# Eight looked-up tables instead of six: staging of the raw tables, buffer sharing in SBUF, and table splitting spread over the first tile

A Trainium2 kernel in raw Bass, reviewed for correctness before it was run.

## The reference

~~~python
import numpy as np
import jax
import jax.numpy as jnp
def _softmax(x, axis=-1):
    return jax.nn.softmax(x, axis=axis)
def _gelu(x):
    return jax.nn.gelu(x, approximate=True)
def _silu(x):
    return jax.nn.silu(x)
def _sigmoid(x):
    return jax.nn.sigmoid(x)
def _layernorm(x, axis=-1, eps=1e-05):
    m = jnp.mean(x, axis=axis, keepdims=True)
    v = jnp.var(x, axis=axis, keepdims=True)
    return (x - m) / jnp.sqrt(v + eps)
def _scatter_add(tgt, idx, src, axis=0):
    return tgt.at[idx].add(src)
def _segment_sum(src, seg, n):
    return jax.ops.segment_sum(src, seg, n)
kernel_name = 'mk_dlrm_tower_d1_rec_r8_e22437'
def setup_inputs(seed: int=0):
    np.random.seed(seed)
    _w = jnp.asarray
    def _rec_inputs():
        import jax
        import jax.numpy as jnp
        _tk = jax.random.key(seed)
        ids = jnp.stack([jax.random.randint(jax.random.fold_in(_tk, 200 + f), (2048,), 0, v, jnp.int32) for f, v in enumerate([12500, 12500, 1250, 125000, 12500, 12500, 1250, 12500, 1000, 1000, 1000, 1000, 12500, 1250, 12500, 1000, 1000, 1000, 1000, 1000, 12500, 12500, 1250, 1000, 1000, 1000])], axis=1)
        tbl_0 = 0.05 * jax.random.normal(jax.random.fold_in(_tk, 500 + 0), (12500, 128), jnp.float32)
        tbl_1 = 0.05 * jax.random.normal(jax.random.fold_in(_tk, 500 + 1), (12500, 128), jnp.float32)
        tbl_2 = 0.05 * jax.random.normal(jax.random.fold_in(_tk, 500 + 2), (1250, 128), jnp.float32)
        tbl_3 = 0.05 * jax.random.normal(jax.random.fold_in(_tk, 500 + 3), (125000, 128), jnp.float32)
        tbl_4 = 0.05 * jax.random.normal(jax.random.fold_in(_tk, 500 + 4), (12500, 128), jnp.float32)
        tbl_5 = 0.05 * jax.random.normal(jax.random.fold_in(_tk, 500 + 5), (12500, 128), jnp.float32)
        tbl_6 = 0.05 * jax.random.normal(jax.random.fold_in(_tk, 500 + 6), (1250, 128), jnp.float32)
        tbl_7 = 0.05 * jax.random.normal(jax.random.fold_in(_tk, 500 + 7), (12500, 128), jnp.float32)
        tbl_8 = 0.05 * jax.random.normal(jax.random.fold_in(_tk, 500 + 8), (1000, 128), jnp.float32)
        tbl_9 = 0.05 * jax.random.normal(jax.random.fold_in(_tk, 500 + 9), (1000, 128), jnp.float32)
        tbl_10 = 0.05 * jax.random.normal(jax.random.fold_in(_tk, 500 + 10), (1000, 128), jnp.float32)
        tbl_11 = 0.05 * jax.random.normal(jax.random.fold_in(_tk, 500 + 11), (1000, 128), jnp.float32)
        tbl_12 = 0.05 * jax.random.normal(jax.random.fold_in(_tk, 500 + 12), (12500, 128), jnp.float32)
        tbl_13 = 0.05 * jax.random.normal(jax.random.fold_in(_tk, 500 + 13), (1250, 128), jnp.float32)
        tbl_14 = 0.05 * jax.random.normal(jax.random.fold_in(_tk, 500 + 14), (12500, 128), jnp.float32)
        tbl_15 = 0.05 * jax.random.normal(jax.random.fold_in(_tk, 500 + 15), (1000, 128), jnp.float32)
        tbl_16 = 0.05 * jax.random.normal(jax.random.fold_in(_tk, 500 + 16), (1000, 128), jnp.float32)
        tbl_17 = 0.05 * jax.random.normal(jax.random.fold_in(_tk, 500 + 17), (1000, 128), jnp.float32)
        tbl_18 = 0.05 * jax.random.normal(jax.random.fold_in(_tk, 500 + 18), (1000, 128), jnp.float32)
        tbl_19 = 0.05 * jax.random.normal(jax.random.fold_in(_tk, 500 + 19), (1000, 128), jnp.float32)
        tbl_20 = 0.05 * jax.random.normal(jax.random.fold_in(_tk, 500 + 20), (12500, 128), jnp.float32)
        tbl_21 = 0.05 * jax.random.normal(jax.random.fold_in(_tk, 500 + 21), (12500, 128), jnp.float32)
        tbl_22 = 0.05 * jax.random.normal(jax.random.fold_in(_tk, 500 + 22), (1250, 128), jnp.float32)
        tbl_23 = 0.05 * jax.random.normal(jax.random.fold_in(_tk, 500 + 23), (1000, 128), jnp.float32)
        tbl_24 = 0.05 * jax.random.normal(jax.random.fold_in(_tk, 500 + 24), (1000, 128), jnp.float32)
        tbl_25 = 0.05 * jax.random.normal(jax.random.fold_in(_tk, 500 + 25), (1000, 128), jnp.float32)
        _rk = jax.random.fold_in(_tk, 7)
        r_dense_features = -0.000520686 + 1.00062 * jax.random.normal(jax.random.fold_in(_rk, 101), (2048, 128), jnp.float32)
        W_top1 = 0.0405887 * jax.random.normal(jax.random.fold_in(_tk, 801), (607, 512), jnp.float32)
        W_top2 = 0.0441942 * jax.random.normal(jax.random.fold_in(_tk, 802), (512, 256), jnp.float32)
        W_top3 = 0.0625 * jax.random.normal(jax.random.fold_in(_tk, 803), (256, 1), jnp.float32)
        b_top1 = jnp.zeros((512,), jnp.float32)
        b_top2 = jnp.zeros((256,), jnp.float32)
        return (r_dense_features, ids, tbl_0, tbl_1, tbl_2, tbl_3, tbl_4, tbl_5, tbl_6, tbl_7, tbl_8, tbl_9, tbl_10, tbl_11, tbl_12, tbl_13, tbl_14, tbl_15, tbl_16, tbl_17, tbl_18, tbl_19, tbl_20, tbl_21, tbl_22, tbl_23, tbl_24, tbl_25, W_top1, b_top1, W_top2, b_top2, W_top3)
    r_dense_features, ids, tbl_0, tbl_1, tbl_2, tbl_3, tbl_4, tbl_5, tbl_6, tbl_7, tbl_8, tbl_9, tbl_10, tbl_11, tbl_12, tbl_13, tbl_14, tbl_15, tbl_16, tbl_17, tbl_18, tbl_19, tbl_20, tbl_21, tbl_22, tbl_23, tbl_24, tbl_25, W_top1, b_top1, W_top2, b_top2, W_top3 = _rec_inputs()
    def _L0_rec_setup():
        import jax, jax.numpy as jnp
        import numpy as np
        F = 26
        N = F + 1
        _TRIU_I, _TRIU_J = np.triu_indices(N, k=1)
        key = jax.random.key(seed)
        k1, k2 = jax.random.split(key)
        B, D = (2048, 128)
        dense_features = jax.random.normal(k1, (B, D), dtype=jnp.float32)
        sparse_features = jax.random.normal(k2, (B, F, D), dtype=jnp.float32)
        return {'dense_features': dense_features, 'sparse_features': sparse_features}
    _L0_rec_all = _L0_rec_setup()
    _L0_rec_in = {k: v for k, v in _L0_rec_all.items() if k in ()}
    del _L0_rec_all
    return {'r_dense_features': r_dense_features, 'ids': ids, 'tbl_0': tbl_0, 'tbl_1': tbl_1, 'tbl_2': tbl_2, 'tbl_3': tbl_3, 'tbl_4': tbl_4, 'tbl_5': tbl_5, 'tbl_6': tbl_6, 'tbl_7': tbl_7, 'tbl_8': tbl_8, 'tbl_9': tbl_9, 'tbl_10': tbl_10, 'tbl_11': tbl_11, 'tbl_12': tbl_12, 'tbl_13': tbl_13, 'tbl_14': tbl_14, 'tbl_15': tbl_15, 'tbl_16': tbl_16, 'tbl_17': tbl_17, 'tbl_18': tbl_18, 'tbl_19': tbl_19, 'tbl_20': tbl_20, 'tbl_21': tbl_21, 'tbl_22': tbl_22, 'tbl_23': tbl_23, 'tbl_24': tbl_24, 'tbl_25': tbl_25, 'W_top1': W_top1, 'b_top1': b_top1, 'W_top2': W_top2, 'b_top2': b_top2, 'W_top3': W_top3}
def reference(r_dense_features, ids, tbl_0, tbl_1, tbl_2, tbl_3, tbl_4, tbl_5, tbl_6, tbl_7, tbl_8, tbl_9, tbl_10, tbl_11, tbl_12, tbl_13, tbl_14, tbl_15, tbl_16, tbl_17, tbl_18, tbl_19, tbl_20, tbl_21, tbl_22, tbl_23, tbl_24, tbl_25, W_top1, b_top1, W_top2, b_top2, W_top3):
    import jax
    import jax.numpy as jnp
    def _L0_rec_ref(dense_features, sparse_features):
        import jax, jax.numpy as jnp
        import numpy as np
        F = 26
        N = F + 1
        _TRIU_I, _TRIU_J = np.triu_indices(N, k=1)
        combined = jnp.concatenate([dense_features[:, None, :], sparse_features], axis=1)
        interactions = jnp.einsum('bnd,bmd->bnm', combined, combined)
        interactions_flat = interactions[:, _TRIU_I, _TRIU_J]
        return jnp.concatenate([dense_features, interactions_flat], axis=1)
    e = jnp.stack([tbl_0[ids[:, 0]], tbl_1[ids[:, 1]], tbl_2[ids[:, 2]], tbl_3[ids[:, 3]], tbl_4[ids[:, 4]], tbl_5[ids[:, 5]], tbl_6[ids[:, 6]], tbl_7[ids[:, 7]], tbl_8[ids[:, 8]], tbl_9[ids[:, 9]], tbl_10[ids[:, 10]], tbl_11[ids[:, 11]], tbl_12[ids[:, 12]], tbl_13[ids[:, 13]], tbl_14[ids[:, 14]], tbl_15[ids[:, 15]], tbl_16[ids[:, 16]], tbl_17[ids[:, 17]], tbl_18[ids[:, 18]], tbl_19[ids[:, 19]], tbl_20[ids[:, 20]], tbl_21[ids[:, 21]], tbl_22[ids[:, 22]], tbl_23[ids[:, 23]], tbl_24[ids[:, 24]], tbl_25[ids[:, 25]]], axis=1)
    z = _L0_rec_ref(r_dense_features, e)
    z = z.reshape(z.shape[0], -1)
    h = jnp.concatenate([z, r_dense_features], axis=1)
    h = jnp.maximum(h @ W_top1 + b_top1, 0.0)
    h = jnp.maximum(h @ W_top2 + b_top2, 0.0)
    y = h @ W_top3
    return y
_drawn_inputs = setup_inputs
def setup_inputs(seed=0):
    import zlib
    import numpy as np
    out = dict(_drawn_inputs(seed))
    spreads = {'b_top1': (0.0, 0.1), 'b_top2': (0.0, 0.1)}
    factors = {}
    for name, (base, spread) in spreads.items():
        noise = np.random.default_rng([zlib.crc32(name.encode()), seed]).standard_normal(out[name].shape)
        drawn = base * np.exp(spread * noise) if base else spread * noise
        out[name] = jnp.asarray(drawn.astype(out[name].dtype))
    for name, factor in factors.items():
        out[name] = (out[name] * factor).astype(out[name].dtype)
    return out
~~~

## The kernel before

This version passed the check below.

~~~python
import numpy as np
import concourse.bass as bass
from concourse import mybir
from contextlib import ExitStack
P = 128
D = 128
TABLES = 26
FEATURES = TABLES + 1
SLOT = 28
LOOKED = [8, 9, 10, 11, 15, 16]
GATHERED = [k for k in range(TABLES) if k not in LOOKED]
LOOKS = len(LOOKED)
PARTS = 8
GROUP_OF = 4
GROUPS = -(-len(GATHERED) // GROUP_OF)
STEPS = 2
IN_QUADRANT = P // STEPS // 4
SHIFTS = (FEATURES - 1) // 2
CHUNK_I = 9
CHUNKS = FEATURES // CHUNK_I
CHUNK_ROWS = CHUNK_I * SHIFTS
BANK = 512
H1 = 512
H2 = 256
L1 = H1 // P
L2 = H2 // P
def tables_of(group):
    return GATHERED[group * GROUP_OF:(group + 1) * GROUP_OF]
def runs_of(group):
    runs = []
    for n, k in enumerate(tables_of(group)):
        if runs and runs[-1][1] + runs[-1][2] == k:
            runs[-1][2] += 1
        else:
            runs.append([n, k, 1])
    return runs
def looks_after(group):
    return [r for r in range(LOOKS) if 1 + r * (GROUPS - 1) // LOOKS == group]
def build(nc, dense_t, ids, ids_t, tables, w1_dense, w1_pairs, b1, w2, b2, w3, y):
    fp32, fp32r, int32 = mybir.dt.float32, mybir.dt.float32r, mybir.dt.int32
    ALU = mybir.AluOpType
    ACT = mybir.ActivationFunctionType
    batch = ids.shape[0]
    tiles = batch // P
    assert batch % (2 * P) == 0 and tiles >= 6
    look_rows = tables[LOOKED[0]].shape[0] // PARTS
    assert all(tables[k].shape[0] == look_rows * PARTS for k in LOOKED)
    assert look_rows <= P and look_rows * PARTS <= 4096
    ctx = ExitStack()
    with ctx:
        def sbuf(name, shape, dt=fp32):
            return ctx.enter_context(nc.sbuf_tensor(name, shape, dt))
        def psum(name, shape):
            return ctx.enter_context(nc.psum_tensor(name, shape, fp32))
        def sem(name):
            return ctx.enter_context(nc.semaphore(name))
        rows = [sbuf(f"rows{u}", [P, len(GATHERED), D]) for u in range(2)]
        index = [sbuf(f"index{u}", [P, TABLES], int32) for u in range(2)]
        turned = sbuf("turned", [D, 2, P, SLOT])
        grams = [sbuf(f"grams{u}", [P, FEATURES, P]) for u in range(2)]
        pairs = [sbuf(f"pairs{u}", [P, CHUNKS, P]) for u in range(2)]
        hidden1 = sbuf("hidden1", [P, L1, P])
        hidden2 = sbuf("hidden2", [P, L2, P])
        y_row = sbuf("y_row", [1, batch])
        dense_sb = sbuf("dense_sb", [D, batch])
        identity = sbuf("identity", [P, P])
        look_ids_int = sbuf("look_ids_int", [LOOKS, batch], int32)
        look_ids = sbuf("look_ids", [P, batch], fp32r)
        spreader_made = sbuf("spreader_made", [P, LOOKS, P])
        spreader = sbuf("spreader", [P, LOOKS, P], fp32r)
        row_number_int = sbuf("row_number_int", [P, PARTS], int32)
        row_number = sbuf("row_number", [P, PARTS])
        table_high = sbuf("table_high", [P, LOOKS, PARTS, D], fp32r)
        table_low = sbuf("table_low", [P, LOOKS, PARTS, D], fp32r)
        match = [sbuf(f"match{b}", [P, PARTS, 2 * P], fp32r) for b in range(2)]
        w1_dense_two = sbuf("w1_dense_two", [D, 2, H1])
        w1_dense_sum = sbuf("w1_dense_sum", [D, H1])
        w1_pairs_sb = sbuf("w1_pairs_sb", [CHUNK_ROWS, CHUNKS, H1])
        w2_sb = sbuf("w2_sb", [P, L1, H2])
        w3_sb = sbuf("w3_sb", [P, L2])
        b1_sb = sbuf("b1_sb", [P, L1])
        b2_sb = sbuf("b2_sb", [P, L2])
        scratch = [nc.dram_tensor(f"scratch{u}", (FEATURES, FEATURES + SHIFTS, P), fp32).ap() for u in range(2)]
        def raw_table(n):
            flat = grams[n % 2][0:look_rows].rearrange("p j s -> p (j s)")
            at = n // 2 * PARTS * D
            assert at + PARTS * D <= FEATURES * P
            return flat[:, at:at + PARTS * D]
        turn_ps = [psum(f"turn_ps{b}", [P, BANK]) for b in range(2)]
        gram_ps = [psum(f"gram_ps{b}", [P, BANK]) for b in range(2)]
        layer1_ps = psum("layer1_ps", [P, L1, P])
        layer23_ps = psum("layer23_ps", [P, BANK // P, P])
        layer2_ps = layer23_ps[:, 0:L2, :]
        layer3_ps = layer23_ps[0:1, L2, :]
        spread_ps = psum("spread_ps", [P, BANK])
        look_ps = psum("look_ps", [P, BANK])
        index_in = [sem(f"index_in{u}") for u in range(2)]
        look_ids_in = sem("look_ids_in")
        raw_tables_in = sem("raw_tables_in")
        dense_in = sem("dense_in")
        weights_in = sem("weights_in")
        gathered = [[sem(f"gathered{u}_{g}") for g in range(GROUPS)] for u in range(2)]
        tiles_opened = sem("tiles_opened")
        zeroed = sem("zeroed")
        identity_made = sem("identity_made")
        look_constants_made = sem("look_constants_made")
        look_constants_ready = sem("look_constants_ready")
        look_ids_zero = sem("look_ids_zero")
        look_ids_ready = sem("look_ids_ready")
        tables_high = sem("tables_high")
        tables_split = sem("tables_split")
        weights_summed = sem("weights_summed")
        turn_done = [sem(f"turn_done{u}") for u in range(2)]
        turned_dve = sem("turned_dve")
        turned_act = sem("turned_act")
        spread_done = sem("spread_done")
        match_ready = sem("match_ready")
        look_done = sem("look_done")
        looked = sem("looked")
        gram_done = sem("gram_done")
        grams_dve = sem("grams_dve")
        grams_act = sem("grams_act")
        scratch_in = [sem(f"scratch_in{u}") for u in range(2)]
        pairs_in = [sem(f"pairs_in{u}") for u in range(2)]
        layer1_done = sem("layer1_done")
        hidden1_ready = sem("hidden1_ready")
        layer2_done = sem("layer2_done")
        hidden2_ready = sem("hidden2_ready")
        layer3_done = sem("layer3_done")
        y_copied = sem("y_copied")
        y_stored = sem("y_stored")
        WRITES, READS = 2 * 16, CHUNKS * 16
        def after(eng, sem, count):
            if not isinstance(count, int) or count > 0:
                eng.wait_ge(sem, count)
        def bank_of(u, group):
            return (GROUPS * u + group) % 2
        def groups_in_bank(bank, m, u, group):
            return GROUPS * m + (GROUPS * u + group + 1 - bank) // 2
        block = ctx.enter_context(nc.Block())
        @block.sync
        def _(sp):
            def known(value):
                return value if isinstance(value, int) else sp.snap(sp.to_reg(value))
            def load_index(m, u):
                first = known((2 * m + u) * P)
                after(sp, turn_done[u], known(GROUPS * m))
                sp.dma_start(index[u][:], ids[bass.ds(first, P), :]).then_inc(index_in[u], 16)
            def repack(m, u):
                t = 2 * m + u
                copied, reads, writes, layer1s = (
                    known(v) for v in (STEPS * (t + 1), READS * m, WRITES * (m + 1), t - 1))
                sp.wait_ge(grams_dve, copied)
                sp.wait_ge(grams_act, copied)
                after(sp, pairs_in[u], reads)
                sp.dma_start(scratch[u][:, 0:FEATURES, :], grams[u][0:FEATURES]).then_inc(scratch_in[u], 16)
                sp.dma_start(scratch[u][:, FEATURES:, :],
                             grams[u][0:FEATURES, 0:SHIFTS, :]).then_inc(scratch_in[u], 16)
                sp.wait_ge(scratch_in[u], writes)
                after(sp, layer1_done, layer1s)
                width = FEATURES + SHIFTS
                for c in range(CHUNKS):
                    first = c * CHUNK_I * (width + 1) + 1
                    skewed = bass.AP(scratch[u].tensor, first * P, [[(width + 1) * P, CHUNK_I], [P, SHIFTS], [1, P]])
                    sp.dma_start(pairs[u][0:CHUNK_ROWS, c, :], skewed).then_inc(pairs_in[u], 16)
            load_index(0, 0)
            load_index(0, 1)
            for n, k in enumerate(LOOKED):
                sp.dma_start(look_ids_int[n:n + 1, :], ids_t[k:k + 1, :]).then_inc(look_ids_in, 16)
            for n, k in enumerate(LOOKED):
                sp.dma_start(raw_table(n), tables[k].rearrange("(p c) d -> p (c d)", c=PARTS)).then_inc(
                    raw_tables_in, 16)
            sp.dma_start(dense_sb[:], dense_t).then_inc(dense_in, 16)
            sp.dma_start(w1_dense_two[:], w1_dense).then_inc(weights_in, 16)
            sp.dma_start(w1_pairs_sb[:], w1_pairs).then_inc(weights_in, 16)
            sp.dma_start(b1_sb[:], b1).then_inc(weights_in, 16)
            sp.dma_start(w2_sb[:], w2).then_inc(weights_in, 16)
            sp.dma_start(b2_sb[:], b2).then_inc(weights_in, 16)
            sp.dma_start(w3_sb[:], w3).then_inc(weights_in, 16)
            for u in range(2):
                load_index(1, u)
                repack(0, u)
            with sp.Fori(2, tiles // 2) as m:
                for u in range(2):
                    load_index(m, u)
                    repack(m - 1, u)
            for u in range(2):
                repack(tiles // 2 - 1, u)
            sp.wait_ge(y_copied, tiles + 1)
            sp.dma_start(y, y_row[:]).then_inc(y_stored, 16)
            sp.wait_ge(y_stored, 16)
        @block.gpsimd
        def _(pool):
            def gather_tile(m, u):
                after(pool, turn_done[u], GROUPS * m)
                pool.wait_ge(index_in[u], 16 * (m + 1))
                pool.sem_inc(tiles_opened, 1)
                for group in range(GROUPS):
                    for n, k in enumerate(tables_of(group)):
                        pool.indirect_dma_start(
                            out=rows[u][:, group * GROUP_OF + n, :], out_offset=None, in_=tables[k],
                            in_offset=bass.IndirectOffsetOnAxis(ap=index[u][:, k:k + 1], axis=0),
                        ).then_inc(gathered[u][group], 16)
            nc.gpsimd.memset(identity[:], 0.0).then_inc(zeroed, 1)
            nc.gpsimd.memset(spreader_made[:], 0.0).then_inc(zeroed, 1)
            pool.wait_ge(zeroed, 2)
            nc.gpsimd.affine_select(out=identity[:], in_=identity[:], compare_op=ALU.not_equal, fill=1.0,
                                    base=0, pattern=[[-1, P]], channel_multiplier=1).then_inc(identity_made, 1)
            nc.gpsimd.affine_select(out=spreader_made[:], in_=spreader_made[:], compare_op=ALU.not_equal,
                                    fill=1.0, base=0, pattern=[[-1, LOOKS], [0, P]],
                                    channel_multiplier=1).then_inc(look_constants_made, 1)
            nc.gpsimd.iota(row_number_int[:], pattern=[[1, PARTS]], base=0,
                           channel_multiplier=PARTS).then_inc(look_constants_made, 1)
            gather_tile(0, 0)
            gather_tile(0, 1)
            with pool.Fori(1, tiles // 2) as m:
                gather_tile(m, 0)
                gather_tile(m, 1)
        @block.tensor
        def _(pe):
            def turn(m, u, group):
                bank = bank_of(u, group)
                after(pe, (turned_dve, turned_act)[bank], groups_in_bank(bank, m, u, group))
                ks = tables_of(group)
                pe.wait_ge(gathered[u][group], 16 * len(ks) * (m + 1))
                for n in range(len(ks)):
                    last = nc.tensor.transpose(turn_ps[bank][:, n * P:(n + 1) * P],
                                               rows[u][:, group * GROUP_OF + n, :], identity[:])
                last.then_inc(turn_done[u], 1)
            def spread(m, r):
                after(pe, match_ready, LOOKS * m + r)
                nc.tensor.matmul(spread_ps[:, 0:2 * P], spreader[:, r, :], look_ids[:, bass.ts(m, 2 * P)],
                                 start=True, stop=True).then_inc(spread_done, 1)
            def look(m, r):
                if r + 1 < LOOKS:
                    spread(m, r + 1)
                pe.wait_ge(match_ready, LOOKS * m + r + 1)
                after(pe, looked, LOOKS * m + r)
                for c in range(PARTS):
                    for part in (table_high, table_low):
                        last = nc.tensor.matmul(look_ps[:, 0:2 * P], part[0:look_rows, r, c, :],
                                                match[r % 2][0:look_rows, c, :],
                                                start=(c == 0 and part is table_high),
                                                stop=(c == PARTS - 1 and part is table_low))
                last.then_inc(look_done, 1)
            def gram(m, u, step):
                t = 2 * m + u
                if step == 0:
                    pe.wait_ge(turned_dve, groups_in_bank(0, m, u, GROUPS))
                    pe.wait_ge(turned_act, groups_in_bank(1, m, u, GROUPS))
                    pe.wait_ge(looked, LOOKS * (m + 1))
                after(pe, grams_dve, STEPS * t + step - 1)
                after(pe, grams_act, STEPS * t + step - 1)
                for s in range(4):
                    for x in range(IN_QUADRANT):
                        of_sample = turned[:, u, (step * 4 + s) * IN_QUADRANT + x, 0:FEATURES]
                        last = nc.tensor.matmul(
                            gram_ps[step][s * 32:s * 32 + FEATURES, x * FEATURES:(x + 1) * FEATURES],
                            of_sample, of_sample, start=True, stop=True)
                last.then_inc(gram_done, 1)
            def layer1(m, u):
                pe.wait_ge(pairs_in[u], READS * (m + 1))
                for o in range(L1):
                    nc.tensor.matmul(layer1_ps[:, o, :], w1_dense_sum[:, o * P:(o + 1) * P],
                                     dense_sb[:, bass.ts(2 * m + u, P)], start=True, stop=False)
                    for c in range(CHUNKS):
                        last = nc.tensor.matmul(layer1_ps[:, o, :], w1_pairs_sb[:, c, o * P:(o + 1) * P],
                                                pairs[u][0:CHUNK_ROWS, c, :],
                                                start=False, stop=(c == CHUNKS - 1))
                last.then_inc(layer1_done, 1)
            def layer2(m, u):
                t = 2 * m + u
                pe.wait_ge(hidden1_ready, t + 1)
                pe.wait_ge(y_copied, t + 1)
                for o in range(L2):
                    for c in range(L1):
                        last = nc.tensor.matmul(layer2_ps[:, o, :], w2_sb[:, c, o * P:(o + 1) * P],
                                                hidden1[:, c, :], start=(c == 0), stop=(c == L1 - 1))
                last.then_inc(layer2_done, 1)
            def layer3(m, u):
                pe.wait_ge(hidden2_ready, 2 * m + u + 1)
                for c in range(L2):
                    last = nc.tensor.matmul(layer3_ps, w3_sb[:, c:c + 1], hidden2[:, c, :],
                                            start=(c == 0), stop=(c == L2 - 1))
                last.then_inc(layer3_done, 1)
            def tile(m, u, grams=True, layers=True):
                gm = m - 1 + u
                if u == 0:
                    spread(m, 0)
                for group in range(GROUPS):
                    turn(m, u, group)
                    if grams and group < STEPS:
                        gram(gm, 1 - u, group)
                    if layers and group == GROUPS - 3:
                        layer1(m - 1, u)
                    if layers and group == GROUPS - 2:
                        layer2(m - 1, u)
                    if layers and group == GROUPS - 1:
                        layer3(m - 1, u)
                    if u == 0:
                        for r in looks_after(group):
                            look(m, r)
            pe.wait_ge(identity_made, 1)
            pe.wait_ge(look_ids_ready, 1)
            pe.wait_ge(look_constants_ready, 1)
            pe.wait_ge(tables_split, LOOKS)
            tile(0, 0, grams=False, layers=False)
            tile(0, 1, layers=False)
            pe.wait_ge(weights_summed, 1)
            pe.wait_ge(dense_in, 16)
            with pe.Fori(1, tiles // 2) as m:
                tile(m, 0)
                tile(m, 1)
            last_m = tiles // 2 - 1
            for step in range(STEPS):
                gram(last_m, 1, step)
            for u in range(2):
                layer1(last_m, u)
                layer2(last_m, u)
                layer3(last_m, u)
        def take_turned(eng, copy, done, m, u, group):
            eng.wait_ge(turn_done[u], GROUPS * m + group + 1)
            bank = turn_ps[bank_of(u, group)]
            for n, k, length in runs_of(group):
                last = copy(turned[:, u, :, 1 + k:1 + k + length],
                            bank[:, n * P:(n + length) * P].rearrange("d (f s) -> d s f", f=length))
            last.then_inc(done, 1)
        def take_gram(eng, copy, done, quadrants, m, u, step):
            eng.wait_ge(gram_done, STEPS * (2 * m + u) + step + 1)
            if step == 0:
                after(eng, scratch_in[u], WRITES * m)
            for s in quadrants:
                sample = (step * 4 + s) * IN_QUADRANT
                last = copy(grams[u][0:FEATURES, :, sample:sample + IN_QUADRANT],
                            gram_ps[step][s * 32:s * 32 + FEATURES, 0:IN_QUADRANT * FEATURES].rearrange(
                                "i (x j) -> i j x", j=FEATURES))
            last.then_inc(done, 1)
        @block.vector
        def _(dve):
            def matches(m, r):
                dve.wait_ge(spread_done, LOOKS * m + r + 1)
                before = LOOKS * m + r - 2 if r >= 2 else LOOKS * (m - 1) + max(
                    q for q in range(LOOKS) if q % 2 == r)
                after(dve, look_done, before + 1)
                shape = [look_rows, PARTS, 2 * P]
                nc.vector.tensor_tensor(
                    match[r % 2][0:look_rows], spread_ps[0:look_rows, 0:2 * P].unsqueeze(1).broadcast_to(shape),
                    row_number[0:look_rows].unsqueeze(2).broadcast_to(shape),
                    ALU.is_equal).then_inc(match_ready, 1)
            def relu2(m, u):
                dve.wait_ge(layer2_done, 2 * m + u + 1)
                for o in range(L2):
                    last = nc.vector.tensor_scalar(hidden2[:, o, :], layer2_ps[:, o, :], b2_sb[:, o:o + 1], 0.0,
                                                   ALU.add, ALU.max)
                last.then_inc(hidden2_ready, 1)
            def copy_y(m, u):
                t = 2 * m + u
                dve.wait_ge(layer3_done, t + 1)
                nc.vector.tensor_copy(y_row[:, bass.ts(t, P)], layer3_ps).then_inc(y_copied, 1)
            def take_steps(m, u, step):
                take_gram(dve, nc.vector.tensor_copy, grams_dve, (0, 1), m, u, step)
            def tile(m, u, grams=True, layers=True):
                gm = m - 1 + u
                if u == 0:
                    matches(m, 0)
                for group in range(GROUPS):
                    if bank_of(u, group) == 0:
                        take_turned(dve, nc.vector.tensor_copy, turned_dve, m, u, group)
                    if grams and group < STEPS:
                        take_steps(gm, 1 - u, group)
                    if layers and group == GROUPS - 2:
                        relu2(m - 1, u)
                    if layers and group == GROUPS - 1:
                        copy_y(m - 1, u)
                    if u == 0:
                        for r in looks_after(group):
                            if r + 1 < LOOKS:
                                matches(m, r + 1)
            dve.sem_inc(y_copied, 1)
            nc.vector.memset(look_ids[:].bitcast(fp32), 0.0).then_inc(look_ids_zero, 1)
            dve.wait_ge(look_constants_made, 2)
            nc.vector.tensor_copy(spreader[:], spreader_made[:])
            nc.vector.tensor_copy(row_number[:], row_number_int[:]).then_inc(look_constants_ready, 1)
            dve.wait_ge(look_ids_zero, 1)
            dve.wait_ge(look_ids_in, 16 * LOOKS)
            nc.vector.tensor_copy(look_ids[0:LOOKS], look_ids_int[:]).then_inc(look_ids_ready, 1)
            for n in range(LOOKS):
                dve.wait_ge(tables_high, n + 1)
                nc.vector.tensor_tensor(table_low[0:look_rows, n].rearrange("p c d -> p (c d)"), raw_table(n),
                                        table_high[0:look_rows, n].bitcast(fp32).rearrange("p c d -> p (c d)"),
                                        ALU.subtract).then_inc(tables_split, 1)
            dve.wait_ge(look_constants_ready, 1)
            tile(0, 0, grams=False, layers=False)
            dve.wait_ge(weights_in, 6 * 16)
            nc.vector.tensor_tensor(w1_dense_sum[:], w1_dense_two[:, 0, :], w1_dense_two[:, 1, :],
                                    ALU.add).then_inc(weights_summed, 1)
            tile(0, 1, layers=False)
            with dve.Fori(1, tiles // 2) as m:
                tile(m, 0)
                tile(m, 1)
            last_m = tiles // 2 - 1
            for step in range(STEPS):
                take_steps(last_m, 1, step)
            for u in range(2):
                relu2(last_m, u)
                copy_y(last_m, u)
        @block.scalar
        def _(act):
            def relu1(m, u):
                act.wait_ge(layer1_done, 2 * m + u + 1)
                for o in range(L1):
                    last = nc.scalar.activation(hidden1[:, o, :], layer1_ps[:, o, :], ACT.Relu,
                                                bias=b1_sb[:, o:o + 1])
                last.then_inc(hidden1_ready, 1)
            def take_look(m, r):
                act.wait_ge(look_done, LOOKS * m + r + 1)
                if r == 0:
                    nc.scalar.copy(turned[:, :, :, 0],
                                   dense_sb[:, bass.ts(m, 2 * P)].rearrange("d (u s) -> d u s", u=2))
                nc.scalar.copy(turned[:, :, :, 1 + LOOKED[r]],
                               look_ps[:, 0:2 * P].rearrange("d (u s) -> d u s", u=2)).then_inc(looked, 1)
            def take_steps(m, u, step):
                take_gram(act, nc.scalar.copy, grams_act, (2, 3), m, u, step)
            def tile(m, u, grams=True, layers=True):
                gm = m - 1 + u
                for group in range(GROUPS):
                    if bank_of(u, group) == 1:
                        take_turned(act, nc.scalar.copy, turned_act, m, u, group)
                    if grams and group < STEPS:
                        take_steps(gm, 1 - u, group)
                    if layers and group == GROUPS - 3:
                        relu1(m - 1, u)
                    if u == 0:
                        for r in looks_after(group):
                            take_look(m, r)
            for n in range(LOOKS):
                act.wait_ge(raw_tables_in, 16 * LOOKS)
                nc.scalar.copy(table_high[0:look_rows, n].rearrange("p c d -> p (c d)"),
                               raw_table(n)).then_inc(tables_high, 1)
            act.wait_ge(dense_in, 16)
            tile(0, 0, grams=False, layers=False)
            tile(0, 1, layers=False)
            act.wait_ge(weights_in, 6 * 16)
            with act.Fori(1, tiles // 2) as m:
                tile(m, 0)
                tile(m, 1)
            last_m = tiles // 2 - 1
            for step in range(STEPS):
                take_steps(last_m, 1, step)
            for u in range(2):
                relu1(last_m, u)
def kernel(**inputs):
    import concourse.bacc as bacc
    from concourse.bass_utils import run_bass_kernel_spmd
    a = {name: np.ascontiguousarray(value) for name, value in inputs.items()}
    w1, w2, w3 = a["W_top1"], a["W_top2"], a["W_top3"]
    batch = a["ids"].shape[0]
    n_pairs = FEATURES * (FEATURES - 1) // 2
    w1_dense = np.stack([w1[:D], w1[D + n_pairs:]], axis=1)
    row_of = {}
    for i in range(FEATURES):
        for j in range(i + 1, FEATURES):
            row_of[i, j] = D + len(row_of)
    order = [row_of[min(i, (i + s) % FEATURES), max(i, (i + s) % FEATURES)]
             for i in range(FEATURES) for s in range(1, SHIFTS + 1)]
    w1_pairs = w1[order].reshape(CHUNKS, CHUNK_ROWS, H1).transpose(1, 0, 2)
    arrays = {
        "dense_t": a["r_dense_features"].T, "ids": a["ids"], "ids_t": a["ids"].T,
        **{f"table{k}": a[f"tbl_{k}"] for k in range(TABLES)},
        "w1_dense": w1_dense, "w1_pairs": w1_pairs, "b1": a["b_top1"].reshape(L1, P).T,
        "w2": w2.reshape(L1, P, H2).transpose(1, 0, 2), "b2": a["b_top2"].reshape(L2, P).T,
        "w3": w3.reshape(L2, P).T,
    }
    arrays = {name: np.ascontiguousarray(v) for name, v in arrays.items()}
    nc = bacc.Bacc("TRN2", target_bir_lowering=False, num_devices=1)
    ap = {name: nc.dram_tensor(f"in_{name}", v.shape, mybir.dt.from_np(v.dtype), kind="ExternalInput").ap()
          for name, v in arrays.items()}
    y = nc.dram_tensor("out_y", (1, batch), mybir.dt.float32, kind="ExternalOutput").ap()
    build(nc, ap["dense_t"], ap["ids"], ap["ids_t"], [ap[f"table{k}"] for k in range(TABLES)],
          ap["w1_dense"], ap["w1_pairs"], ap["b1"], ap["w2"], ap["b2"], ap["w3"], y)
    result = run_bass_kernel_spmd(nc, [{f"in_{name}": v for name, v in arrays.items()}], core_ids=[0])
    return result.results[0]["out_y"].reshape(batch, 1)
~~~

## The change

Two more 1000-row tables (17 and 18) move from indirect gathers to one-hot matmul lookups, leaving 18 gathered tables in five groups. To make room, the integer ids share `y_row`, the spreader is built in place, the summed dense weights overwrite one of their addends, and raw tables are staged in `grams` and the second half of `turned`. The high/low split of each table leaves the prologue. It is interleaved with the groups of the first tile, with one DMA semaphore per table, so the pipeline starts before all tables have arrived.

~~~diff
--- before.py
+++ after.py
@@ -6,9 +6,9 @@
 D = 128
 TABLES = 26
 FEATURES = TABLES + 1
 SLOT = 28
-LOOKED = [8, 9, 10, 11, 15, 16]
+LOOKED = [8, 9, 10, 11, 15, 16, 17, 18]
 GATHERED = [k for k in range(TABLES) if k not in LOOKED]
 LOOKS = len(LOOKED)
 PARTS = 8
 GROUP_OF = 4
@@ -35,8 +35,10 @@
             runs.append([n, k, 1])
     return runs
 def looks_after(group):
     return [r for r in range(LOOKS) if 1 + r * (GROUPS - 1) // LOOKS == group]
+def splits_after(group):
+    return [n for n in range(LOOKS) if n * (GROUPS - 1) // LOOKS == group]
 def build(nc, dense_t, ids, ids_t, tables, w1_dense, w1_pairs, b1, w2, b2, w3, y):
     fp32, fp32r, int32 = mybir.dt.float32, mybir.dt.float32r, mybir.dt.int32
     ALU = mybir.AluOpType
     ACT = mybir.ActivationFunctionType
@@ -44,9 +46,9 @@
     tiles = batch // P
     assert batch % (2 * P) == 0 and tiles >= 6
     look_rows = tables[LOOKED[0]].shape[0] // PARTS
     assert all(tables[k].shape[0] == look_rows * PARTS for k in LOOKED)
-    assert look_rows <= P and look_rows * PARTS <= 4096
+    assert look_rows <= P and look_rows * PARTS <= 4096 and LOOKS <= 9
     ctx = ExitStack()
     with ctx:
         def sbuf(name, shape, dt=fp32):
             return ctx.enter_context(nc.sbuf_tensor(name, shape, dt))
@@ -60,33 +62,31 @@
         grams = [sbuf(f"grams{u}", [P, FEATURES, P]) for u in range(2)]
         pairs = [sbuf(f"pairs{u}", [P, CHUNKS, P]) for u in range(2)]
         hidden1 = sbuf("hidden1", [P, L1, P])
         hidden2 = sbuf("hidden2", [P, L2, P])
-        y_row = sbuf("y_row", [1, batch])
+        y_row = sbuf("y_row", [LOOKS, batch])
         dense_sb = sbuf("dense_sb", [D, batch])
         identity = sbuf("identity", [P, P])
-        look_ids_int = sbuf("look_ids_int", [LOOKS, batch], int32)
+        look_ids_int = y_row[:].bitcast(int32)
         look_ids = sbuf("look_ids", [P, batch], fp32r)
-        spreader_made = sbuf("spreader_made", [P, LOOKS, P])
         spreader = sbuf("spreader", [P, LOOKS, P], fp32r)
         row_number_int = sbuf("row_number_int", [P, PARTS], int32)
         row_number = sbuf("row_number", [P, PARTS])
         table_high = sbuf("table_high", [P, LOOKS, PARTS, D], fp32r)
         table_low = sbuf("table_low", [P, LOOKS, PARTS, D], fp32r)
         match = [sbuf(f"match{b}", [P, PARTS, 2 * P], fp32r) for b in range(2)]
         w1_dense_two = sbuf("w1_dense_two", [D, 2, H1])
-        w1_dense_sum = sbuf("w1_dense_sum", [D, H1])
+        w1_dense_sum = w1_dense_two[:, 0, :]
         w1_pairs_sb = sbuf("w1_pairs_sb", [CHUNK_ROWS, CHUNKS, H1])
         w2_sb = sbuf("w2_sb", [P, L1, H2])
         w3_sb = sbuf("w3_sb", [P, L2])
         b1_sb = sbuf("b1_sb", [P, L1])
         b2_sb = sbuf("b2_sb", [P, L2])
         scratch = [nc.dram_tensor(f"scratch{u}", (FEATURES, FEATURES + SHIFTS, P), fp32).ap() for u in range(2)]
         def raw_table(n):
-            flat = grams[n % 2][0:look_rows].rearrange("p j s -> p (j s)")
-            at = n // 2 * PARTS * D
-            assert at + PARTS * D <= FEATURES * P
-            return flat[:, at:at + PARTS * D]
+            place = (grams[0][0:look_rows], grams[1][0:look_rows], turned[0:look_rows, 1])[n // 3]
+            at = n % 3 * PARTS * D
+            return place.rearrange("p a b -> p (a b)")[:, at:at + PARTS * D]
         turn_ps = [psum(f"turn_ps{b}", [P, BANK]) for b in range(2)]
         gram_ps = [psum(f"gram_ps{b}", [P, BANK]) for b in range(2)]
         layer1_ps = psum("layer1_ps", [P, L1, P])
         layer23_ps = psum("layer23_ps", [P, BANK // P, P])
@@ -95,9 +95,9 @@
         spread_ps = psum("spread_ps", [P, BANK])
         look_ps = psum("look_ps", [P, BANK])
         index_in = [sem(f"index_in{u}") for u in range(2)]
         look_ids_in = sem("look_ids_in")
-        raw_tables_in = sem("raw_tables_in")
+        raw_table_in = [sem(f"raw_table_in{n}") for n in range(LOOKS)]
         dense_in = sem("dense_in")
         weights_in = sem("weights_in")
         gathered = [[sem(f"gathered{u}_{g}") for g in range(GROUPS)] for u in range(2)]
         tiles_opened = sem("tiles_opened")
@@ -168,9 +168,9 @@
             for n, k in enumerate(LOOKED):
                 sp.dma_start(look_ids_int[n:n + 1, :], ids_t[k:k + 1, :]).then_inc(look_ids_in, 16)
             for n, k in enumerate(LOOKED):
                 sp.dma_start(raw_table(n), tables[k].rearrange("(p c) d -> p (c d)", c=PARTS)).then_inc(
-                    raw_tables_in, 16)
+                    raw_table_in[n], 16)
             sp.dma_start(dense_sb[:], dense_t).then_inc(dense_in, 16)
             sp.dma_start(w1_dense_two[:], w1_dense).then_inc(weights_in, 16)
             sp.dma_start(w1_pairs_sb[:], w1_pairs).then_inc(weights_in, 16)
             sp.dma_start(b1_sb[:], b1).then_inc(weights_in, 16)
@@ -186,9 +186,9 @@
                     repack(m - 1, u)
             for u in range(2):
                 repack(tiles // 2 - 1, u)
             sp.wait_ge(y_copied, tiles + 1)
-            sp.dma_start(y, y_row[:]).then_inc(y_stored, 16)
+            sp.dma_start(y, y_row[0:1, :]).then_inc(y_stored, 16)
             sp.wait_ge(y_stored, 16)
         @block.gpsimd
         def _(pool):
             def gather_tile(m, u):
@@ -201,13 +201,13 @@
                             out=rows[u][:, group * GROUP_OF + n, :], out_offset=None, in_=tables[k],
                             in_offset=bass.IndirectOffsetOnAxis(ap=index[u][:, k:k + 1], axis=0),
                         ).then_inc(gathered[u][group], 16)
             nc.gpsimd.memset(identity[:], 0.0).then_inc(zeroed, 1)
-            nc.gpsimd.memset(spreader_made[:], 0.0).then_inc(zeroed, 1)
+            nc.gpsimd.memset(spreader[:].bitcast(fp32), 0.0).then_inc(zeroed, 1)
             pool.wait_ge(zeroed, 2)
             nc.gpsimd.affine_select(out=identity[:], in_=identity[:], compare_op=ALU.not_equal, fill=1.0,
                                     base=0, pattern=[[-1, P]], channel_multiplier=1).then_inc(identity_made, 1)
-            nc.gpsimd.affine_select(out=spreader_made[:], in_=spreader_made[:], compare_op=ALU.not_equal,
+            nc.gpsimd.affine_select(out=spreader[:], in_=spreader[:].bitcast(fp32), compare_op=ALU.not_equal,
                                     fill=1.0, base=0, pattern=[[-1, LOOKS], [0, P]],
                                     channel_multiplier=1).then_inc(look_constants_made, 1)
             nc.gpsimd.iota(row_number_int[:], pattern=[[1, PARTS]], base=0,
                            channel_multiplier=PARTS).then_inc(look_constants_made, 1)
@@ -233,8 +233,10 @@
                                  start=True, stop=True).then_inc(spread_done, 1)
             def look(m, r):
                 if r + 1 < LOOKS:
                     spread(m, r + 1)
+                if isinstance(m, int):
+                    pe.wait_ge(tables_split, r + 1)
                 pe.wait_ge(match_ready, LOOKS * m + r + 1)
                 after(pe, looked, LOOKS * m + r)
                 for c in range(PARTS):
                     for part in (table_high, table_low):
@@ -302,9 +304,8 @@
                             look(m, r)
             pe.wait_ge(identity_made, 1)
             pe.wait_ge(look_ids_ready, 1)
             pe.wait_ge(look_constants_ready, 1)
-            pe.wait_ge(tables_split, LOOKS)
             tile(0, 0, grams=False, layers=False)
             tile(0, 1, layers=False)
             pe.wait_ge(weights_summed, 1)
             pe.wait_ge(dense_in, 16)
@@ -346,8 +347,13 @@
                 nc.vector.tensor_tensor(
                     match[r % 2][0:look_rows], spread_ps[0:look_rows, 0:2 * P].unsqueeze(1).broadcast_to(shape),
                     row_number[0:look_rows].unsqueeze(2).broadcast_to(shape),
                     ALU.is_equal).then_inc(match_ready, 1)
+            def split_low(n):
+                dve.wait_ge(tables_high, n + 1)
+                nc.vector.tensor_tensor(table_low[0:look_rows, n].rearrange("p c d -> p (c d)"), raw_table(n),
+                                        table_high[0:look_rows, n].bitcast(fp32).rearrange("p c d -> p (c d)"),
+                                        ALU.subtract).then_inc(tables_split, 1)
             def relu2(m, u):
                 dve.wait_ge(layer2_done, 2 * m + u + 1)
                 for o in range(L2):
                     last = nc.vector.tensor_scalar(hidden2[:, o, :], layer2_ps[:, o, :], b2_sb[:, o:o + 1], 0.0,
@@ -355,12 +361,12 @@
                 last.then_inc(hidden2_ready, 1)
             def copy_y(m, u):
                 t = 2 * m + u
                 dve.wait_ge(layer3_done, t + 1)
-                nc.vector.tensor_copy(y_row[:, bass.ts(t, P)], layer3_ps).then_inc(y_copied, 1)
+                nc.vector.tensor_copy(y_row[0:1, bass.ts(t, P)], layer3_ps).then_inc(y_copied, 1)
             def take_steps(m, u, step):
                 take_gram(dve, nc.vector.tensor_copy, grams_dve, (0, 1), m, u, step)
-            def tile(m, u, grams=True, layers=True):
+            def tile(m, u, grams=True, layers=True, split=False):
                 gm = m - 1 + u
                 if u == 0:
                     matches(m, 0)
                 for group in range(GROUPS):
@@ -371,29 +377,26 @@
                     if layers and group == GROUPS - 2:
                         relu2(m - 1, u)
                     if layers and group == GROUPS - 1:
                         copy_y(m - 1, u)
+                    if split:
+                        for n in splits_after(group):
+                            split_low(n)
                     if u == 0:
                         for r in looks_after(group):
                             if r + 1 < LOOKS:
                                 matches(m, r + 1)
             dve.sem_inc(y_copied, 1)
             nc.vector.memset(look_ids[:].bitcast(fp32), 0.0).then_inc(look_ids_zero, 1)
             dve.wait_ge(look_constants_made, 2)
-            nc.vector.tensor_copy(spreader[:], spreader_made[:])
             nc.vector.tensor_copy(row_number[:], row_number_int[:]).then_inc(look_constants_ready, 1)
             dve.wait_ge(look_ids_zero, 1)
             dve.wait_ge(look_ids_in, 16 * LOOKS)
-            nc.vector.tensor_copy(look_ids[0:LOOKS], look_ids_int[:]).then_inc(look_ids_ready, 1)
-            for n in range(LOOKS):
-                dve.wait_ge(tables_high, n + 1)
-                nc.vector.tensor_tensor(table_low[0:look_rows, n].rearrange("p c d -> p (c d)"), raw_table(n),
-                                        table_high[0:look_rows, n].bitcast(fp32).rearrange("p c d -> p (c d)"),
-                                        ALU.subtract).then_inc(tables_split, 1)
+            nc.vector.tensor_copy(look_ids[0:LOOKS], look_ids_int).then_inc(look_ids_ready, 1)
             dve.wait_ge(look_constants_ready, 1)
-            tile(0, 0, grams=False, layers=False)
+            tile(0, 0, grams=False, layers=False, split=True)
             dve.wait_ge(weights_in, 6 * 16)
-            nc.vector.tensor_tensor(w1_dense_sum[:], w1_dense_two[:, 0, :], w1_dense_two[:, 1, :],
+            nc.vector.tensor_tensor(w1_dense_sum, w1_dense_two[:, 0, :], w1_dense_two[:, 1, :],
                                     ALU.add).then_inc(weights_summed, 1)
             tile(0, 1, layers=False)
             with dve.Fori(1, tiles // 2) as m:
                 tile(m, 0)
@@ -411,35 +414,39 @@
                 for o in range(L1):
                     last = nc.scalar.activation(hidden1[:, o, :], layer1_ps[:, o, :], ACT.Relu,
                                                 bias=b1_sb[:, o:o + 1])
                 last.then_inc(hidden1_ready, 1)
+            def split_high(n):
+                act.wait_ge(raw_table_in[n], 16)
+                nc.scalar.copy(table_high[0:look_rows, n].rearrange("p c d -> p (c d)"),
+                               raw_table(n)).then_inc(tables_high, 1)
             def take_look(m, r):
                 act.wait_ge(look_done, LOOKS * m + r + 1)
+                if isinstance(m, int) and r == 0:
+                    act.wait_ge(dense_in, 16)
                 if r == 0:
                     nc.scalar.copy(turned[:, :, :, 0],
                                    dense_sb[:, bass.ts(m, 2 * P)].rearrange("d (u s) -> d u s", u=2))
                 nc.scalar.copy(turned[:, :, :, 1 + LOOKED[r]],
                                look_ps[:, 0:2 * P].rearrange("d (u s) -> d u s", u=2)).then_inc(looked, 1)
             def take_steps(m, u, step):
                 take_gram(act, nc.scalar.copy, grams_act, (2, 3), m, u, step)
-            def tile(m, u, grams=True, layers=True):
+            def tile(m, u, grams=True, layers=True, split=False):
                 gm = m - 1 + u
                 for group in range(GROUPS):
                     if bank_of(u, group) == 1:
                         take_turned(act, nc.scalar.copy, turned_act, m, u, group)
                     if grams and group < STEPS:
                         take_steps(gm, 1 - u, group)
                     if layers and group == GROUPS - 3:
                         relu1(m - 1, u)
+                    if split:
+                        for n in splits_after(group):
+                            split_high(n)
                     if u == 0:
                         for r in looks_after(group):
                             take_look(m, r)
-            for n in range(LOOKS):
-                act.wait_ge(raw_tables_in, 16 * LOOKS)
-                nc.scalar.copy(table_high[0:look_rows, n].rearrange("p c d -> p (c d)"),
-                               raw_table(n)).then_inc(tables_high, 1)
-            act.wait_ge(dense_in, 16)
-            tile(0, 0, grams=False, layers=False)
+            tile(0, 0, grams=False, layers=False, split=True)
             tile(0, 1, layers=False)
             act.wait_ge(weights_in, 6 * 16)
             with act.Fori(1, tiles // 2) as m:
                 tile(m, 0)
~~~

## The check

The check is the build for the chip, then a run in the instruction-level simulator with its race detector on. The run must end, and the outputs must be finite and agree with the reference within bounds. The ways it can end:

A. it passes
B. a data race: two accesses to the same memory (SBUF, PSUM or DRAM) that nothing orders, a PSUM bank conflict among them
C. a semaphore race: a wait that different increments can meet, or an increment or clear that is not ordered with a wait and can change what the wait sees
D. deadlock or hang: instructions wait on each other for ever, whether the build finds the cycle, the simulator stops, or the run times out
E. NaN or inf turns up in an output or on the way
F. wrong values: finite, but they differ from the reference by more than the check allows
G. a read of memory that was never written or still holds another tile's data, or an access out of bounds
H. the build refuses the kernel: no space, an operand or instruction that the hardware rules do not allow, or a check of the builder such as low-precision accumulation
I. the chip stops the program with an error

## The review, before the run

**Highest risk: raw tables 6 and 7 in `turned`.**
`raw_table(n)` now places n = 0..2 in `grams[0]`, 3..5 in `grams[1]` and 6, 7 in `turned[0:look_rows, 1]`. Flattened as sample*28 + slot, tables 6 and 7 take columns 0..2047 of the u=1 half, on partitions 0..124. This is safe only if nothing writes the u=1 half before both splits end.

`take_turned` respects that, because u=1 is written only in `tile(0, 1)`. `take_look` does not. It runs in `tile(0, 0)` and writes both halves: `nc.scalar.copy(turned[:, :, :, 0], ...)` and `turned[:, :, :, 1 + LOOKED[r]]`, each with `u=2`.

The schedule with GROUPS=5 and LOOKS=8:
- `splits_after`: group 0 has n=0,1; group 1 has 2,3; group 2 has 4,5; group 3 has 6,7.
- `looks_after`: group 1 has r=0,1; group 2 has 2,3; group 3 has 4,5; group 4 has 6,7.

ScalarE therefore runs `take_look(0, 0)` in group 1, after waiting only for `raw_table_in[0..3]`, `turn_done[0]`, `look_done` and `dense_in`. It writes slots 0 and 9 of u=1, into bytes that the DMA into `raw_table(6)` writes too; `raw_table_in[6]` is first awaited in group 3. Whether the `dense_in` wait helps is not settled. The dense load was issued later on the same queue, but the Trainium skill's "DMA: Bandwidth & Descriptors" says completion is not FIFO per issuing engine. These are two writes to the same bytes with no wait on `raw_table_in[6]` between them.

A second pair needs no assumption about DMA. In group 3 ScalarE does `split_high(6)`, `split_high(7)`, then `take_look(0, 4)`, which writes slot 16. VectorE's `split_low(6)` and `split_low(7)` read those columns after `tables_high` 7 and 8.
- `take_look(0, 4)` waits for `look_done` 5. That needs `tables_split` 5, `looked` 4 and `match_ready` 5.
- `matches(0, 4)` is issued at the end of VectorE's group 2, before `split_low(6)`.
- So nothing orders the VectorE read against the ScalarE write.

Even with lucky timing, dense and looked-up columns replace table entries before the split. The values would be wrong too, but the race detector should report first.

**Checked and found safe**
- `grams` staging: three tables take 3072 of 3456 columns. `look(0, 7)` waits `tables_split` 8 before the first `gram`, so `take_gram` comes after every split.
- `y_row` as `look_ids_int`: VectorE reads the ids before `look_ids_ready`. `copy_y` follows through `layer3_done`, and the store takes row 0 only.
- `w1_dense_sum` in place: same-index elementwise add; PE waits `weights_summed`.
- `spreader` in place: `zeroed` 2 orders memset and select. PE gets it through `look_constants_made` 2, then `look_constants_ready`. The fp32r output of `affine_select` is the one new operand form.
- `raw_table_in[n]`: one DMA, one wait of 16. `look_ids_in`: 8 DMAs, wait 128.
- `tables_split`: `r + 1` is met by in-order VectorE increments.
- `match` reuse at r=0,1 waits for looks 6 and 7 of the previous pair.
- Deadlock: splits 2k and 2k+1 fall in group k and looks 2k and 2k+1 in group k+1 on all three engines. `matches(0, r+1)` needs `spread(0, r+1)` and look r-1. No cycle found.
- SBUF: about 206,640 bytes per partition (204,592 before), under the 208 KiB usable.
- PSUM: unchanged tensors. The last group holds two tables, and the wait of `16 * len(ks)` follows it.
- Numerics: the ids stay below 4096 and the high/low split is unchanged.

Least trust: `turned[0:look_rows, 1]` in `raw_table`, against `take_look`.

Chances: A 3%, B 84%, C 1%, D 1%, E 1%, F 5%, G 1%, H 4%, I 0%.
Forecast: B.

## The result

The version failed with a data race.

~~~text
RaceCondition: Single-core race (core 0)
READ(turned) without proper synchronization with prior op WRITE(turned) which is Activation instruction #12, but this READ is only synchronized with Activation instructions through #11.
Prior Instruction I-1895 : ACT TensorCopy wait:S[look_done]>=4 out=[dt.float32@turned_set+12:[[7168, 128], [28, 256]]] in=[dt.float32@look_ps_set:[[512, 128], [1, 256]]]  update:S[looked]++1
Current Instruction I-1899 : ACT TensorCopy wait:S[raw_table_in6]>=16 out=[dt.float32r@table_high_set+6144:[[8192, 125], [1, 1024]]] in=[dt.float32@turned_set+3584:[[7168, 125], [1, 1024]]]  update:S[tables_high]++1
~~~

## The repair

A later version passed the same check. Against the failing version:

~~~diff
--- before.py
+++ after.py
@@ -47,7 +47,7 @@
     assert batch % (2 * P) == 0 and tiles >= 6
     look_rows = tables[LOOKED[0]].shape[0] // PARTS
     assert all(tables[k].shape[0] == look_rows * PARTS for k in LOOKED)
-    assert look_rows <= P and look_rows * PARTS <= 4096 and LOOKS <= 9
+    assert look_rows <= P and look_rows * PARTS <= 4096 and 2 <= LOOKS <= 8
     ctx = ExitStack()
     with ctx:
         def sbuf(name, shape, dt=fp32):
@@ -83,8 +83,8 @@
         b2_sb = sbuf("b2_sb", [P, L2])
         scratch = [nc.dram_tensor(f"scratch{u}", (FEATURES, FEATURES + SHIFTS, P), fp32).ap() for u in range(2)]
         def raw_table(n):
-            place = (grams[0][0:look_rows], grams[1][0:look_rows], turned[0:look_rows, 1])[n // 3]
-            at = n % 3 * PARTS * D
+            place = turned[0:look_rows, 1] if n < 2 else grams[(n - 2) // 3][0:look_rows]
+            at = (n if n < 2 else (n - 2) % 3) * PARTS * D
             return place.rearrange("p a b -> p (a b)")[:, at:at + PARTS * D]
         turn_ps = [psum(f"turn_ps{b}", [P, BANK]) for b in range(2)]
         gram_ps = [psum(f"gram_ps{b}", [P, BANK]) for b in range(2)]
@@ -423,6 +423,7 @@
                 act.wait_ge(look_done, LOOKS * m + r + 1)
                 if isinstance(m, int) and r == 0:
                     act.wait_ge(dense_in, 16)
+                    act.wait_ge(tables_split, 2)
                 if r == 0:
                     nc.scalar.copy(turned[:, :, :, 0],
                                    dense_sb[:, bass.ts(m, 2 * P)].rearrange("d (u s) -> d u s", u=2))
~~~

## Which parts matter

Each of these was run through the same check:

- only the part of the repair at lines 50 to 50 (from `assert look_rows <= P and look_rows * PARTS <= 4096 and LOOKS <= 9`) of the failing version: failed with a data race, as before
- only the part of the repair at lines 86 to 87 (from `place = (grams[0][0:look_rows], grams[1][0:look_rows], turned[0:look_r`) of the failing version: failed with a data race ("RaceCondition: Single-core race (core 0) / WRITE(turned) without proper synchronization with prior op READ(turned) which is DVE instruction #7, but this WRITE is only synchronized with DVE instructions through #6. / Prior Instruction I-1663 : DVE TensorTensor wait:S[tables_high]>=2 out=[dt.float32r@table_low_set+1024:[[8192, 125], [1, 1024]]] in=[dt.float32@turned_set+4608:[[7168, 125], [1, 1024]], dt.float32@table_high_set+1024:[[8192, 125], [1, 1024]]] op=AluOpType.subtract  update:S[tables_split]++1")
- only the part of the repair at lines 426 to 426 (from `if r == 0:`) of the failing version: failed with a data race, as before
- the repair without its part at lines 50 to 50 (from `assert look_rows <= P and look_rows * PARTS <= 4096 and LOOKS <= 9`) of the failing version: passed the check
- the repair without its part at lines 86 to 87 (from `place = (grams[0][0:look_rows], grams[1][0:look_rows], turned[0:look_r`) of the failing version: failed with a data race, as before
- the repair without its part at lines 426 to 426 (from `if r == 0:`) of the failing version: failed with a data race ("RaceCondition: Single-core race (core 0) / WRITE(turned) without proper synchronization with prior op READ(turned) which is DVE instruction #7, but this WRITE is only synchronized with DVE instructions through #6. / Prior Instruction I-1663 : DVE TensorTensor wait:S[tables_high]>=2 out=[dt.float32r@table_low_set+1024:[[8192, 125], [1, 1024]]] in=[dt.float32@turned_set+4608:[[7168, 125], [1, 1024]], dt.float32@table_high_set+1024:[[8192, 125], [1, 1024]]] op=AluOpType.subtract  update:S[tables_split]++1")

## Why

**The fault.** `raw_table(n)` stages tables n = 6 and 7 in the u=1 half of `turned`: `place = (grams[0][0:look_rows], grams[1][0:look_rows], turned[0:look_rows, 1])[n // 3]`. The same change moves the splits into `tile(0, 0)`. There `splits_after` gives n = 6, 7 to group 3, while `looks_after` puts `take_look` r = 0, 1 in group 1 and r = 2, 3 in group 2. Each `take_look` writes one slot of every sample in both halves of `turned`, and r = 0 also writes slot 0. The looks therefore write into the staging bytes before the splits read them.

**The message.** ScalarE's compute instructions in `tile(0, 0)` count as follows:
- Group 0: `split_high(0)` and `(1)`, #1 and #2.
- Group 1: `take_turned` #3, `split_high(2)` and `(3)` #4 and #5, the dense copy #6, the looks r = 0 and 1 #7 and #8.
- Group 2: `split_high(4)` and `(5)` #9 and #10, the looks r = 2 and 3 #11 and #12.

#12 is the write at `turned_set+12`: slot 12 = 1 + `LOOKED[3]`, with `look_done` 4. In group 3, `split_high(6)` reads `turned_set+3584`, and 3584 = 128 * 28 is the start of the u=1 half.

"Through #11" also follows. `look(0, 3)` waits for `looked` 3, which #11 raises, and its `look_done` 4 carries that back to ScalarE. No wait covers #12, since `looked` 4 is first awaited by PE in `look(0, 4)`.

Ordering that pair would not mend the values. By then slots 0 and 9 to 12 have been written, which is 5 slots in 37 samples, or 185 of the 1024 staged columns of table 17. If the table's load landed before those writes, the split reads features in their place. A wait for `looked` 4 before the split would only move or silence the report (not run).

**The repair.** Two of its three parts are needed.
- The new `place` puts tables 0 and 1 in `turned` and 2 to 7 in `grams`. The `turned` tables are now split in group 0, while the first `take_look` is in group 1. Without this part the check fails as before.
- `act.wait_ge(tables_split, 2)` orders the first `take_look` after VectorE's last read of `turned`. Without it the tool names DVE #7, `split_low(1)`. VectorE's count is memset, two copies, `matches`, `take_turned`, `split_low(0)` #6, `split_low(1)` #7. `look(0, 0)` waits only for `tables_split` 1, so ScalarE knows of #6 and not #7.

Either part alone failed with a race; with both but without the changed assert, the check passed. The assert matches the new capacity, two tables plus two times three, and did not matter here.

This is a cure. The wait for `tables_split` 2 also implies that both `split_high` reads are finished, and ScalarE has itself waited for both loads.

**Not settled.** The failing version has no wait on `raw_table_in[6]` between the load of table 6 and the writes of `take_look(0, 0)`. It also leaves `split_low(6)` unordered with `take_look(0, 4)`. The tool stopped at another pair and reported neither. Whether the detector treats loads on one queue as ordered is not shown. The wrong values were never compared.

## On a chip

Yes. By ScalarE's own program order four looks write into the staging bytes of table 6 before `split_high(6)` reads them, so if the table's load landed before those writes, `table_high` and `table_low` take feature values; if it landed later, it overwrote features in `turned`. This rests on the code; no chip run is shown.

## The review in hindsight

The review was right in letter and place. The deciding step was to lay `splits_after` (group 3 for n = 6, 7) beside `looks_after` (group 1 onward) and to notice that `take_look` writes both halves of `turned` although `tile(0, 0)` works on u = 0.

The pair the tool reported is neither of the two the review worked out. Those were the table load against `take_look(0, 0)`, and VectorE's `split_low(6)` against `take_look(0, 4)`. The reported pair is nearer: `take_look(0, 3)` and then `split_high(6)`, both on ScalarE, with no wait between them that covers the first.

The review touched this only as a matter of values: "dense and looked-up columns replace table entries before the split". That sentence deserved to lead. That the write comes ahead of the read needs no assumption about DMA completion or about VectorE's progress, because reading ScalarE's `tile` from top to bottom shows it.

## What to carry to other kernels

When a buffer is borrowed as staging space, list every writer of its normal contents, including those that write more than the current tile's half, and place the last staged read before the first of them in program order, with an ordering that covers every staged read, the same engine's as well as another engine's. When work is moved out of a prologue into the tile schedule, redo that list, because the wait that used to end all staged reads may have gone, as `pe.wait_ge(tables_split, LOOKS)` has here. A wait that covers item r does not by itself cover item r + 1: here `tables_split` 1 left `split_low(1)` open until a wait for 2 was added. A write and a later read of the same bytes on one engine, as here on ScalarE, also need an ordering that the detector can follow.
